# Last half-size FFN slab folded into the down-projection of the slab before it, with a new tail schedule on the tensor, vector and output queues

A Trainium2 kernel in raw Bass, reviewed for correctness before it was run.

## The reference

~~~python
import numpy as np
import jax
import jax.numpy as jnp
def _softmax(x, axis=-1):
    return jax.nn.softmax(x, axis=axis)
def _gelu(x):
    return jax.nn.gelu(x, approximate=True)
def _silu(x):
    return jax.nn.silu(x)
def _sigmoid(x):
    return jax.nn.sigmoid(x)
def _layernorm(x, axis=-1, eps=1e-05):
    m = jnp.mean(x, axis=axis, keepdims=True)
    v = jnp.var(x, axis=axis, keepdims=True)
    return (x - m) / jnp.sqrt(v + eps)
def _scatter_add(tgt, idx, src, axis=0):
    return tgt.at[idx].add(src)
def _segment_sum(src, seg, n):
    return jax.ops.segment_sum(src, seg, n)
kernel_name = 'mk_xattn_ffn_d1_seqx_r4_b0bbc6'
def setup_inputs(seed: int=0):
    np.random.seed(seed)
    _w = jnp.asarray
    def _rec_inputs():
        import jax
        import jax.numpy as jnp
        _rk = jax.random.key(seed)
        x = -0.000125 + 0.9999 * jax.random.normal(jax.random.fold_in(_rk, 1), (16, 128, 1024), jnp.float32)
        _lenS = 128 - jax.random.randint(jax.random.fold_in(_rk, 7), (16,), 0, max(1, 128 // 4) + 1, jnp.int32)
        _lenS2 = 128 - jax.random.randint(jax.random.fold_in(_rk, 8), (16,), 0, max(1, 128 // 4) + 1, jnp.int32)
        _ctx_4096P = jax.random.normal(jax.random.fold_in(_rk, 11), (16, 16, 1024), jnp.float32)
        _ctx_4096c = jax.random.dirichlet(jax.random.fold_in(_rk, 511), 0.3 * jnp.ones((16,), jnp.float32), (16, 128))
        _ctx_4096t = jnp.einsum('bsk,bkd->bsd', _ctx_4096c, _ctx_4096P)
        _ctx_4096t = _ctx_4096t * jax.lax.rsqrt(jnp.mean(jnp.square(_ctx_4096t)) + 1e-12) * 0.953939
        ctx_4096 = -1.52775e-05 + 0.999936 * (_ctx_4096t + 0.3 * jax.random.normal(jax.random.fold_in(_rk, 611), (16, 128, 1024), jnp.float32))
        return (x, ctx_4096)
    x, ctx_4096 = _rec_inputs()
    def _L0_xattn_setup():
        import jax, jax.numpy as jnp
        import numpy as np
        NUM_HEADS = 8
        def _proj(W, b, x):
            return jnp.einsum('oi,bil->bol', W, x) + b[:, None]
        key = jax.random.key(seed)
        ks = jax.random.split(key, 11)
        B, D, L = (16, 128, 1024)
        s = 1.0 / np.sqrt(D).astype(np.float32)
        return {'x_query': jax.random.normal(ks[0], (B, D, L), jnp.float32), 'x_key': jax.random.normal(ks[1], (B, D, L), jnp.float32), 'x_value': jax.random.normal(ks[2], (B, D, L), jnp.float32), 'Wq': jax.random.normal(ks[3], (D, D), jnp.float32) * s, 'bq': jax.random.normal(ks[4], (D,), jnp.float32) * 0.01, 'Wk': jax.random.normal(ks[5], (D, D), jnp.float32) * s, 'bk': jax.random.normal(ks[6], (D,), jnp.float32) * 0.01, 'Wv': jax.random.normal(ks[7], (D, D), jnp.float32) * s, 'bv': jax.random.normal(ks[8], (D,), jnp.float32) * 0.01, 'Wo': jax.random.normal(ks[9], (D, D), jnp.float32) * s, 'bo': jax.random.normal(ks[10], (D,), jnp.float32) * 0.01}
    _L0_xattn_all = _L0_xattn_setup()
    _L0_xattn_in = {k: v for k, v in _L0_xattn_all.items() if k in ('Wq', 'bq', 'Wk', 'bk', 'Wv', 'bv', 'Wo', 'bo')}
    del _L0_xattn_all
    def _L0_ffn_setup():
        import jax, jax.numpy as jnp
        import numpy as np
        GROUP = 64
        def dequant_q40(w, s, out_features, in_features):
            msb = w >> 4
            lsb = (w & 15 ^ 8) - 8
            g = jnp.concatenate([msb, lsb], axis=1).reshape(-1, GROUP)
            deq = g.astype(s.dtype) * s[:, None]
            return deq.reshape(out_features, in_features)
        key = jax.random.key(seed)
        ks = jax.random.split(key, 7)
        dim, hidden = (1024, 2752)
        B, S = (2, 512)
        def packed(k, din, dout):
            return jax.random.randint(k, (din * dout // GROUP // 2, GROUP), -128, 128, dtype=jnp.int32)
        def scales(k, din, dout):
            return (jax.random.uniform(k, (din * dout // GROUP,), dtype=jnp.float32) + 0.5) * 0.01
        x = jax.random.normal(ks[0], (B, S, dim), dtype=jnp.float32)
        w1 = packed(ks[1], dim, hidden)
        s1 = scales(ks[2], dim, hidden)
        w2 = packed(ks[3], hidden, dim)
        s2 = scales(ks[4], hidden, dim)
        w3 = packed(ks[5], dim, hidden)
        s3 = scales(ks[6], dim, hidden)
        return {'x': x, 'w1': w1, 's1': s1, 'w2': w2, 's2': s2, 'w3': w3, 's3': s3}
    _L0_ffn_all = _L0_ffn_setup()
    _L0_ffn_in = {k: v for k, v in _L0_ffn_all.items() if k in ('w1', 's1', 'w2', 's2', 'w3', 's3')}
    del _L0_ffn_all
    return {'x': x, 'ctx_4096': ctx_4096, 'L0_xattn_Wq': _L0_xattn_in['Wq'], 'L0_xattn_bq': _L0_xattn_in['bq'], 'L0_xattn_Wk': _L0_xattn_in['Wk'], 'L0_xattn_bk': _L0_xattn_in['bk'], 'L0_xattn_Wv': _L0_xattn_in['Wv'], 'L0_xattn_bv': _L0_xattn_in['bv'], 'L0_xattn_Wo': _L0_xattn_in['Wo'], 'L0_xattn_bo': _L0_xattn_in['bo'], 'L0_ffn_w1': _L0_ffn_in['w1'], 'L0_ffn_s1': _L0_ffn_in['s1'], 'L0_ffn_w2': _L0_ffn_in['w2'], 'L0_ffn_s2': _L0_ffn_in['s2'], 'L0_ffn_w3': _L0_ffn_in['w3'], 'L0_ffn_s3': _L0_ffn_in['s3']}
def reference(x, ctx_4096, L0_xattn_Wq, L0_xattn_bq, L0_xattn_Wk, L0_xattn_bk, L0_xattn_Wv, L0_xattn_bv, L0_xattn_Wo, L0_xattn_bo, L0_ffn_w1, L0_ffn_s1, L0_ffn_w2, L0_ffn_s2, L0_ffn_w3, L0_ffn_s3):
    import jax
    import jax.numpy as jnp
    def _L0_xattn_ref(x_query, x_key, x_value, Wq, bq, Wk, bk, Wv, bv, Wo, bo):
        import jax, jax.numpy as jnp
        import numpy as np
        NUM_HEADS = 8
        def _proj(W, b, x):
            return jnp.einsum('oi,bil->bol', W, x) + b[:, None]
        B, D, L = x_query.shape
        h = NUM_HEADS
        Lh = L // h
        q = _proj(Wq, bq, x_query)
        k = _proj(Wk, bk, x_key)
        v = _proj(Wv, bv, x_value)
        qh = q.reshape(B, D, h, Lh).transpose(2, 0, 1, 3)
        kh = k.reshape(B, D, h, Lh).transpose(2, 0, 1, 3)
        vh = v.reshape(B, D, h, Lh).transpose(2, 0, 1, 3)
        scale = 1.0 / jnp.sqrt(jnp.asarray(Lh, x_query.dtype))
        scores = jnp.einsum('hbdk,hbek->hbde', qh, kh) * scale
        p = jax.nn.softmax(scores, axis=-1)
        xh = jnp.einsum('hbde,hbek->hbdk', p, vh)
        x = xh.transpose(1, 2, 0, 3).reshape(B, D, L)
        return _proj(Wo, bo, x)
    def _L0_ffn_ref(x, w1, s1, w2, s2, w3, s3):
        import jax, jax.numpy as jnp
        import numpy as np
        GROUP = 64
        def dequant_q40(w, s, out_features, in_features):
            msb = w >> 4
            lsb = (w & 15 ^ 8) - 8
            g = jnp.concatenate([msb, lsb], axis=1).reshape(-1, GROUP)
            deq = g.astype(s.dtype) * s[:, None]
            return deq.reshape(out_features, in_features)
        dim = x.shape[-1]
        hidden = w1.shape[0] * w1.shape[1] * 2 // dim
        W1 = dequant_q40(w1, s1, hidden, dim)
        W3 = dequant_q40(w3, s3, hidden, dim)
        W2 = dequant_q40(w2, s2, dim, hidden)
        a = jnp.einsum('bsd,hd->bsh', x, W1)
        b = jnp.einsum('bsd,hd->bsh', x, W3)
        h = jax.nn.silu(a) * b
        return jnp.einsum('bsh,dh->bsd', h, W2)
    x = x + _L0_xattn_ref(_layernorm(x, axis=-1), ctx_4096, ctx_4096, L0_xattn_Wq, L0_xattn_bq, L0_xattn_Wk, L0_xattn_bk, L0_xattn_Wv, L0_xattn_bv, L0_xattn_Wo, L0_xattn_bo)
    x = x + _L0_ffn_ref(_layernorm(x, axis=-1), L0_ffn_w1, L0_ffn_s1, L0_ffn_w2, L0_ffn_s2, L0_ffn_w3, L0_ffn_s3)
    return x
_drawn_inputs = setup_inputs
def setup_inputs(seed=0):
    import zlib
    import numpy as np
    out = dict(_drawn_inputs(seed))
    spreads = {}
    factors = {'L0_xattn_bq': 8.0, 'L0_xattn_bk': 8.0, 'L0_xattn_bv': 36.294, 'L0_xattn_bo': 8.0}
    for name, (base, spread) in spreads.items():
        noise = np.random.default_rng([zlib.crc32(name.encode()), seed]).standard_normal(out[name].shape)
        drawn = base * np.exp(spread * noise) if base else spread * noise
        out[name] = jnp.asarray(drawn.astype(out[name].dtype))
    for name, factor in factors.items():
        out[name] = (out[name] * factor).astype(out[name].dtype)
    return out
~~~

## The kernel before

This version passed the check below.

Parts that the change does not touch are left out, as marked.

~~~python
import concourse.bass as bass
from concourse import mybir
from contextlib import ExitStack
def kernel_body(nc, x, ctx_in, wq, bq, wk, bk, wv, bv, wo, bo, w1, s1, w2, s2, w3, s3, out):
    fp32, fp16, i32 = mybir.dt.float32, mybir.dt.float16, mybir.dt.int32
    ALU, ACT, AX = mybir.AluOpType, mybir.ActivationFunctionType, mybir.AxisListType
    B, D, L = x.shape
    P = 128
    H = 8
    LH = L // H
    HH = H // 2
    HL = HH * LH
    G = 64
    F = w1.shape[0] * 2 * G // L
    NT = -(-F // P)
    LAST = F - (NT - 1) * P
    K = L // P
    T = B * D
    TW = 512
    TS = T // TW
    TOK = TW // P
    YG = TOK * L // 512
    GT = TS * YG
    ROWG = F // G
    MB = L // (2 * P)
    EPS = 1e-5
    SCALE = float(LH) ** -0.5
    XS = 10
    WS = 11
    HSH = 13
    TINY = 2.0 ** -40
    LAG = YG + 1
    WARM = 48
    with ExitStack() as stack:
        def sb(name, shape, dt):
            return stack.enter_context(nc.sbuf_tensor(name, shape, dt))
        def sem(name):
            return stack.enter_context(nc.semaphore(name))
        acc = sb("acc", [P, B, L], fp32)
        xT = sb("xT", [P, B, 2, K, D], fp16)
        shared = sb("shared", [P, 10 * L], fp32)
        w13_even = sb("w13_even", [P, 4 * L], fp16)
        raw = sb("raw", [P, 2, 12 * G], i32)
        q_int = sb("q_int", [P, 2, L], i32)
        w_nat16 = sb("w_nat16", [P, 2, 2, L], fp16)
        s1_sb = sb("s1_sb", [P, NT - 1, 2 * K], fp32)
        s3_sb = sb("s3_sb", [P, NT - 1, 2 * K], fp32)
        s31_sb = sb("s31_sb", [P, 2 * K], fp32)
        s2_sb = sb("s2_sb", [P, 2 * MB, ROWG + 1], fp32)
        ident = sb("ident", [P, P], fp32)
# ... lines 51 to 87 left out
        x2_16 = xT[:, B - 1].rearrange("p h k s -> p (h k s)")
        turned = xT[:, B - 2].rearrange("p h k s -> p (h k s)")
        x2_16_last = part(1, 1, fp16)
        w_nat = part(9, 1)
        h_hi = [part(0, 1, fp16), part(1, 1, fp16)]
        h_lo = [part(2, 1, fp16), part(3, 1, fp16)]
        silu_sb = [part(4, 1)[:, 0:TW], part(4, 1)[:, TW:2 * TW]]
        h32 = [part(5, 1)[:, 0:TW], part(5, 1)[:, TW:2 * TW]]
        w13 = [w13_even[:, :], part(6, 2, fp16)]
        w2T = [part(8, 1, fp16), part(9, 1, fp16)]
        def w13_at(slot, which, half):
            o = (2 * which + half) * L
            return w13[slot][:, o:o + L]
        def w2_at(slot, half, odd):
            return w2T[slot][:, half * L:(half + 1) * L].rearrange("p (m r c) -> p r m c", m=MB, r=2)[:, odd]
        bank = [stack.enter_context(nc.psum_tensor(f"bank{n}", [P, 512], fp32)) for n in range(8)]
        q_ps, k_ps, v_ps, s_ps = bank[0:2], bank[2:4], bank[4:6], bank[6:8]
        wop_ps, y_ps = bank[4:6], bank[2:4]
        a_ps, b_ps, o_ps, end_ps = [bank[0], bank[2]], [bank[1], bank[3]], bank[4:6], bank[6:8]
        s_scales = sem("s_scales")
        s_proj_in = sem("s_proj_in")
        s_bias_in = sem("s_bias_in")
        s_ident = sem("s_ident")
        s_projT = sem("s_projT")
        s_proj = sem("s_proj")
        s_bias = sem("s_bias")
        s_smax = sem("s_smax")
        s_smax31 = sem("s_smax31")
        s_smax_all = sem("s_smax_all")
        s_pow = sem("s_pow")
        s_sc = sem("s_sc")
        x_in = [sem("x_in0"), sem("x_in1")]
        c_in = [sem("c_in0"), sem("c_in1")]
        s_bn1, s_mv1, s_ln1, s_rstd1, s_xn = (sem(n) for n in ("s_bn1", "s_mv1", "s_ln1", "s_rstd1", "s_xn"))
        s_bn2, s_mv2, s_ln2, s_rstd2, s_x2 = (sem(n) for n in ("s_bn2", "s_mv2", "s_ln2", "s_rstd2", "s_x2"))
        s_nb1, s_nb2 = sem("s_nb1"), sem("s_nb2")
        s_q, s_k, s_v = sem("s_q"), sem("s_k"), sem("s_v")
# ... lines 125 to 128 left out
        s_rinv = sem("s_rinv")
        s_prob = sem("s_prob")
        s_wop = sem("s_wop")
        s_wope = sem("s_wope")
        s_att = sem("s_att")
        s_res = sem("s_res")
        s_xhi, s_xlo = sem("s_xhi"), sem("s_xlo")
        s_turned = sem("s_turned")
        s_xT = sem("s_xT")
        raw_in = [sem("raw_in0"), sem("raw_in1")]
        s_unp = sem("s_unp")
        s_wf, s_whi, s_wlo = sem("s_wf"), sem("s_whi"), sem("s_wlo")
        s_turn = sem("s_turn")
        w_in = [sem("w1_in"), sem("w3_in"), sem("w2_in")]
        s_ab = sem("s_ab")
        s_silu, s_h, s_hhi, s_hlo = sem("s_silu"), sem("s_h"), sem("s_hhi"), sem("s_hlo")
        s_y = sem("s_y")
        s_acc = sem("s_acc")
        s_y_end = sem("s_y_end")
        s_acc_end = sem("s_acc_end")
        s_out = sem("s_out")
        def after(eng, s, count):
            if not (type(count) is int and count <= 0):
                eng.wait_ge(s, count)
        def num(at):
            return 2 * at[0] + at[1]
        def nxt(at):
            return (at[0], 1) if at[1] == 0 else (at[0] + 1, 0)
        def prv(at):
            return (at[0], 0) if at[1] == 1 else (at[0] - 1, 1)
        END = ((NT - 1) // 2, 1)
        def ups(n):
            return min(GT, n * 4 // 3)
        def ends(n):
            return max(0, (n - LAG) * 4 // 3)
        def is_end(at):
            return type(at[0]) is int and at == END
        def mat(at, m):
            if is_end(at) and m == 2:
                return 3 * NT - 2, 0, (3 * NT - 2) // 2
            return 3 * num(at) + m, (3 * at[1] + m) % 2, 3 * at[0] + (3 * at[1] + m) // 2
        w1_rows = w1.rearrange("(h c) j -> h c j", c=K)
        w3_rows = w3.rearrange("(h c) j -> h c j", c=K)
        w2_rows = w2.rearrange("(m p r) j -> p m r j", p=P, r=ROWG)
        block = stack.enter_context(nc.Block())
        @block.sync
        def _(sp):
            def load_batch(at):
                b = num(at)
                after(sp, s_mv1, b - 1)
                sp.dma_start(acc[:, bass.ds(b, 1), :], x[bass.ds(b, 1)].rearrange("b s l -> s b l")).then_inc(x_in[at[1]], 16)
                after(sp, s_v, 2 * (b - 1))
                sp.dma_start(ctx[at[1]], ctx_in[bass.ds(b, 1)].rearrange("b s l -> s (b l)")).then_inc(c_in[at[1]], 16)
            def load_weights(at, m):
                n, slot, _ = mat(at, m)
# ... lines 184 to 186 left out
                if m < 2:
# ... lines 188 to 190 left out
                    if is_end(at):
                        for rows, w in ((d[0:LAST], w3_rows), (d[LAST:P], w1_rows)):
                            sp.dma_start(rows, w[i * P:F]).then_inc(raw_in[slot], 16)
                    else:
                        for c in (0, half):
                            sp.dma_start(d[:, c:c + half, :], src[bass.ds(i * P, P), c:c + half, :]).then_inc(raw_in[slot], 16)
                else:
                    d = dst.rearrange("p (m r j) -> p m r j", m=MB, r=3)
                    first = ROWG // 2 + i
                    sp.dma_start(d[:, :, 0:1, :], w2_rows[:, :, bass.ds(i, 1), :]).then_inc(raw_in[slot], 16)
                    if is_end(at):
                        sp.dma_start(d[:, :, 1:2, :], w2_rows[:, :, first:first + 1, :]).then_inc(raw_in[slot], 16)
                    else:
                        sp.dma_start(d[:, :, 1:3, :], w2_rows[:, :, bass.ds(first, 2), :]).then_inc(raw_in[slot], 16)
            load_batch((0, 0))
            with nc.allow_non_contiguous_dma(reason="biases and scales, once"):
                for row, b in ((bk_row, bk), (bq_row, bq)):
                    sp.dma_start(row[:, :], b.rearrange("(a o) -> a o", a=1).to_broadcast([P, P])).then_inc(s_bias_in, 16)
                for col, b in ((bv_col, bv), (bo_col, bo)):
                    sp.dma_start(col[:, :], b.rearrange("(o a) -> o a", a=1)).then_inc(s_bias_in, 16)
                load_batch((0, 1))
                full = (NT - 1) * P
                for s, s_sb, half in ((s1, s1_sb, slice(LAST, P)), (s3, s3_sb, slice(0, LAST))):
                    rows = s.rearrange("(h g) -> h g", g=2 * K)
                    sp.dma_start(s_sb[:, :, :], rows[0:full].rearrange("(i p) g -> p i g", p=P)).then_inc(s_scales, 16)
                    sp.dma_start(s31_sb[half, :], rows[full:F]).then_inc(s_scales, 16)
                pairs = s2.rearrange("(m p r k) -> m p r k", p=P, r=2, k=ROWG)
                for m in range(MB):
                    sp.dma_start(s2_sb[:, 2 * m:2 * m + 2, 0:ROWG], pairs[m]).then_inc(s_scales, 16)
            load_weights((0, 0), 0)
            load_weights((0, 0), 1)
            with sp.Fori(1, B // 2) as u:
                load_batch((u, 0))
                load_batch((u, 1))
            load_weights((0, 0), 2)
            with sp.Fori(0, (NT - 2) // 2) as u:
                for at in ((u, 1), (u + 1, 0)):
                    for m in range(3):
                        load_weights(at, m)
            load_weights(END, 0)
            load_weights(END, 2)
            with sp.Fori(0, B) as b:
                sp.wait_ge(s_acc_end, 2 * (b + 1))
                sp.dma_start(out[bass.ds(b, 1)].rearrange("b s l -> s b l"), acc[:, bass.ds(b, 1), :]).then_inc(s_out, 16)
            sp.wait_ge(s_out, 16 * B)
        @block.gpsimd
        def _(pool):
            nc.gpsimd.memset(neg_half[:, :], -0.5)
            nc.gpsimd.memset(ident16[:, :], 0.0).then_inc(s_ident, 1)
            nc.gpsimd.memset(ident[:, :], 0.0).then_inc(s_ident, 1)
            pool.wait_ge(s_ident, 2)
            for m in (ident, ident16):
                nc.gpsimd.affine_select(out=m[:, :], in_=m[:, :], compare_op=ALU.not_equal, fill=1.0, base=0,
                                        pattern=[[-1, P]], channel_multiplier=1).then_inc(s_ident, 1)
            def gate():
                nc.gpsimd.tensor_tensor(gate_pool[:, :], neg_half[:, :], neg_half[:, :], ALU.add)
            def rstd(b, s_ln, ln, s_rstd, r, s_nb, nb, s_used):
                pool.wait_ge(s_ln, 2 * (b + 1))
                after(pool, s_used, b)
                nc.gpsimd.tensor_tensor(r[:, :], ln[:, 1:2], neg_half[:, :], ALU.pow).then_inc(s_rstd, 1)
                pool.wait_ge(s_rstd, b + 1)
                nc.gpsimd.tensor_tensor(nb[:, :], ln[:, 0:1], r[:, :], ALU.mult).then_inc(s_nb, 1)
            def rstd_1(at):
                rstd(num(at), s_ln1, ln1, s_rstd1, rstd1, s_nb1, nb1, s_xn)
            def rstd_2(at):
                rstd(num(at), s_ln2, ln2, s_rstd2, rstd2, s_nb2, nb2, s_x2)
            def scale_prob(at):
                b = num(at)
                for hf in range(2):
                    pool.wait_ge(s_rinv, 2 * b + hf + 1)
                    p = prob[:, hf * HL:(hf + 1) * HL].rearrange("p (h e) -> p h e", h=HH)
                    r = rinv[:, hf * HH:(hf + 1) * HH].unsqueeze(2).to_broadcast([P, HH, LH])
                    nc.gpsimd.tensor_tensor(p, p, r, ALU.mult).then_inc(s_prob, 1)
            def x_low(at, last=False):
                b = num(at)
                pool.wait_ge(s_xhi, b + 1)
                dst = (x2_16_last if last else x2_16)[:, L:2 * L]
                hi = (x2_16_last if last else x2_16)[:, 0:L]
                nc.gpsimd.tensor_tensor(dst, x2, hi, ALU.subtract).then_inc(s_xlo, 1)
            def att_step(at, first=False, ahead=True, first_weights=False):
                if not first:
                    rstd_2(prv(at))
# ... lines 273 to 279 left out
            def normalise_scales():
                pool.wait_ge(s_pow, 8)
                every = slice(0, P)
                for done, (s_sb, rows, n) in enumerate((
                        (s1_sb[:, :, :], every, 0), (s3_sb[:, :, :], every, 1), (s2_sb[:, :, 0:ROWG], every, 2),
                        (s31_sb[0:LAST, :], slice(0, LAST), 1), (s31_sb[LAST:P, :], slice(LAST, P), 0))):
                    if rows != every:
                        pool.wait_ge(s_sc, done)
                    nc.gpsimd.tensor_scalar(s_sb, s_sb, winv[rows, n:n + 1], 1.0, ALU.mult, ALU.mult).then_inc(s_sc, 1)
                pool.wait_ge(s_sc, 5)
                nc.gpsimd.tensor_scalar(s2_sb[:, :, ROWG:ROWG + 1], s2_sb[:, :, ROWG - 1:ROWG], 1.0, 1.0, ALU.mult, ALU.mult).then_inc(s_sc, 1)
            def split(at, m):
                n, slot, _ = mat(at, m)
# ... lines 293 to 296 left out
                gate()
                nc.gpsimd.tensor_scalar(w_nat16[:, slot, 0, :], f, 1.0, 1.0, ALU.mult, ALU.mult).then_inc(s_whi, 1)
                pool.wait_ge(s_whi, n + 1)
                nc.gpsimd.tensor_tensor(w_nat16[:, slot, 1, :], f, w_nat16[:, slot, 0, :], ALU.subtract).then_inc(s_wlo, 1)
            def h_low(at, t):
# ... lines 302 to 304 left out
                nc.gpsimd.tensor_tensor(h_lo[at[1]][:, o:o + TW], h32[t % 2], h_hi[at[1]][:, o:o + TW],
                                        ALU.subtract).then_inc(s_hlo, 1)
            def ffn_step(at):
                for t in range(TS):
# ... lines 309 to 315 left out
            pool.wait_ge(s_smax, 5)
            nc.gpsimd.partition_all_reduce(smax_all[:, :], smax[:, :], P, bass.bass_isa.ReduceOp.max).then_inc(s_smax_all, 1)
            att_step((1, 0))
            normalise_scales()
# ... lines 320 to 345 left out
        def _(act):
# ... lines 347 to 363 left out
            def copy_wop(at):
                b = num(at)
                for hf in range(2):
                    act.wait_ge(s_wop, 2 * b + hf + 1)
                    after(act, s_att, 2 * b)
                    nc.scalar.activation(wop[:, hf * HL:(hf + 1) * HL], wop_ps[hf][:, :], ACT.Copy).then_inc(s_wope, 1)
            def x_high(at, last=False):
                b = num(at)
                act.wait_ge(s_x2, b + 1)
# ... lines 373 to 375 left out
            def turn_x(at, dst=turned, src=x2_16):
# ... lines 377 to 379 left out
                nc.scalar.sem_inc(s_turn, 1)
                act.dma_start(dst.rearrange("p (c s) -> p c s", s=D), src, transpose=True).then_inc(s_turned, 16)
            def place_xT(at):
                b = num(at)
# ... lines 384 to 411 left out
            def weight_slot(at, m):
# ... lines 413 to 422 left out
                act.dma_start(dst.rearrange("p (c r) -> p c r", r=P), w_nat16[:, slot, :, :].rearrange("p h l -> p (h l)"),
                              transpose=True).then_inc(w_in[m], 16)
            def silu(at, t):
                n = TS * num(at) + t
                act.wait_ge(s_ab, n + 1)
                after(act, s_h, n - 1)
                if is_end(at):
                    nc.scalar.activation(silu_sb[t % 2][0:LAST], a_ps[t % 2][LAST:P, :], ACT.Silu,
                                         scale=a_scale[LAST:P, 0:1]).then_inc(s_silu, 1)
                else:
                    nc.scalar.activation(silu_sb[t % 2], a_ps[t % 2][:, :], ACT.Silu, scale=a_scale[:, 0:1]).then_inc(s_silu, 1)
            def h_high(at, t):
                rows = slice(0, LAST if is_end(at) else P)
                act.wait_ge(s_h, TS * num(at) + t + 1)
                after(act, s_y, GT * (num(at) - 1))
                nc.scalar.activation(h_hi[at[1]][rows, t * TW:(t + 1) * TW], h32[t % 2][rows], ACT.Copy).then_inc(s_hhi, 1)
            def ffn_step(at):
                for t in range(TS):
# ... lines 441 to 449 left out
            for n in range(4):
                nc.scalar.activation(wT[:, n, :], bank[6][:, n * P:(n + 1) * P], ACT.Copy).then_inc(s_proj, 1)
            act.wait_ge(s_bias_in, 16 * 4)
            norm_1((0, 0))
# ... lines 454 to 494 left out
        def _(pe):
            def cols(n, w=P):
                return slice(n * w, (n + 1) * w)
            def project(at):
                b = num(at)
                pe.wait_ge(c_in[at[1]], 16 * (at[0] + 1))
                for hf in range(2):
                    after(pe, s_res, 2 * (b - 2) + hf + 1)
                    for h in range(HH):
                        mm = nc.tensor.matmul(k_ps[hf][:, cols(h)], ctx[at[1]][:, cols(hf * HH + h)], wT[:, 0, :], start=True, stop=True)
                    mm.then_inc(s_k, 1)
                for hf in range(2):
                    after(pe, s_ve, 2 * (b - 1) + hf + 1)
                    after(pe, s_wope, 2 * (b - 2) + hf + 1)
                    nc.tensor.matmul(v_ps[hf][:, :], wT[:, 1, :], ctx[at[1]][:, cols(hf, HL)], start=True, stop=True).then_inc(s_v, 1)
                pe.wait_ge(s_xn, b + 1)
                for hf in range(2):
                    for h in range(HH):
                        mm = nc.tensor.matmul(q_ps[hf][:, cols(h)], xn[:, cols(hf * HH + h)], wT[:, 2, :], start=True, stop=True)
                    mm.then_inc(s_q, 1)
            def scores(at):
                b = num(at)
                for hf in range(2):
# ... lines 518 to 520 left out
                    for h in range(HH):
                        c = cols(hf * HH + h)
                        mm = nc.tensor.matmul(s_ps[hf][:, cols(h)], qT[:, c], kT[:, c], start=True, stop=True)
                    mm.then_inc(s_score, 1)
            def wo_prob(at, last):
                b = num(at)
                for hf in range(2):
# ... lines 528 to 530 left out
                    for h in range(HH):
                        mm = nc.tensor.matmul(wop_ps[hf][:, cols(h)], prob[:, cols(hf * HH + h)], wT[:, 3, :], start=True, stop=True)
                    mm.then_inc(s_wop, 1)
            def attend(at, last, ps=y_ps):
                b = num(at)
                for hf in range(2):
# ... lines 537 to 540 left out
                    for h in range(HH):
                        c = cols(hf * HH + h)
                        mm = nc.tensor.matmul(ps[hf][:, cols(h)], wop[:, c], vbuf[at[1]][:, c], start=True, stop=True)
                    mm.then_inc(s_att, 1)
            def att_step(at, first=False):
                scores(at)
                project(nxt(at))
                wo_prob(at, last=False)
                attend(at, last=False)
            def product(dst, w_hi, w_lo, t, k):
                dst = dst[:, :].rearrange("p (b s) -> p b s", s=D)
                x_hi, x_lo = (xT[:, t * TOK:(t + 1) * TOK, half, k, :] for half in range(2))
                nc.tensor.matmul(dst, w_hi, x_hi, start=(k == 0), stop=False)
                nc.tensor.matmul(dst, w_hi, x_lo, start=False, stop=False)
                return nc.tensor.matmul(dst, w_lo, x_hi, start=False, stop=(k == K - 1))
            def gate_up(at, t, piece):
                n = TS * num(at) + t
                m, part_of = piece // 4, piece % 4
                dst = (a_ps, b_ps)[m][t % 2]
                if t == 0 and part_of == 0:
                    pe.wait_ge(w_in[m], 16 * (num(at) + 1))
                if piece == 0:
                    after(pe, s_h, n - 1)
                for k in range(2 * part_of, 2 * part_of + 2):
                    mm = product(dst, w13_at(at[1], m, 0)[:, cols(k)], w13_at(at[1], m, 1)[:, cols(k)], t, k)
                if piece == 7:
                    mm.then_inc(s_ab, 1)
            def down(at, t, g):
                n = GT * num(at) + YG * t + g
                if t == 0 and g == 0:
                    pe.wait_ge(w_in[2], 16 * (num(at) + 1))
                if g == 0:
                    pe.wait_ge(s_hlo, TS * num(at) + t + 1)
                after(pe, s_acc, n if t == g == 0 else n - 1)
                tok, odd = cols(t * TOK + g // 2), g % 2
                dst = o_ps[g % 2][:, :].rearrange("p (m c) -> p m c", m=MB)
                hi, lo = h_hi[at[1]], h_lo[at[1]]
                nc.tensor.matmul(dst, hi[:, tok], w2_at(at[1], 0, odd), start=True, stop=False)
                nc.tensor.matmul(dst, hi[:, tok], w2_at(at[1], 1, odd), start=False, stop=False)
                nc.tensor.matmul(dst, lo[:, tok], w2_at(at[1], 0, odd), start=False, stop=True).then_inc(s_y, 1)
            def gate_up_end(t, k):
                if t == 0 and k == 0:
                    pe.wait_ge(w_in[0], 16 * NT)
                if k == 0:
                    pe.wait_ge(s_h, TS * (NT - 1) + t - 1)
                mm = product(a_ps[t % 2], w13_at(1, 0, 0)[:, cols(k)], w13_at(1, 0, 1)[:, cols(k)], t, k)
                if k == K - 1:
                    mm.then_inc(s_ab, 1)
            def down_end(n):
                if n == 0:
                    pe.wait_ge(w_in[2], 16 * NT)
                if n % YG == 0:
                    pe.wait_ge(s_hlo, TS * (NT - 1) + n // YG + 1)
                after(pe, s_acc_end, n - 1)
                tok, odd = cols(n // 2), n % 2
                dst = end_ps[n % 2][:, :].rearrange("p (m c) -> p m c", m=MB)
                nc.tensor.matmul(dst, h_hi[1][:, tok], w2_at(1, 0, odd), start=True, stop=False)
                nc.tensor.matmul(dst, h_hi[1][0:LAST, tok], w2_at(1, 1, odd)[0:LAST], start=False, stop=True).then_inc(s_y_end, 1)
            def ffn_step(at):
                for t in range(TS):
                    for piece in range(8):
                        gate_up(at, t, piece)
                        down(prv(at), t, piece)
            def gate_up_all(at, t):
                pe.wait_ge(s_xT, 16 * min(TOK * (t + 1), B - 2))
                if t == TS - 1:
                    pe.wait_ge(s_turned, 16 * B)
                for piece in range(8):
                    gate_up(at, t, piece)
            pe.wait_ge(s_ident, 4)
            for n in range(WARM):
                nc.tensor.matmul(bank[7][:, cols(n % 4)], ident16[:, :], ident16[:, :], start=True, stop=True)
            pe.wait_ge(s_proj_in, 16 * 4)
            for n in range(4):
                nc.tensor.transpose(bank[6][:, cols(n)], w_nat[:, cols(n)], ident[:, :]).then_inc(s_projT, 1)
            pe.wait_ge(s_proj, 4)
            project((0, 0))
            att_step((0, 0), first=True)
            att_step((0, 1))
            with pe.Fori(1, B // 2 - 1) as u:
                att_step((u, 0))
                att_step((u, 1))
            last = B // 2 - 1
            att_step((last, 0))
            scores((last, 1))
            gate_up_all((0, 0), 0)
            wo_prob((last, 1), last=True)
            attend((last, 1), last=True, ps=bank[6:8])
            pe.wait_ge(s_res, 2 * (B - 1))
            gate_up_all((0, 0), 1)
            gate_up_all((0, 0), 2)
            gate_up_all((0, 0), 3)
            ffn_step((0, 1))
            with pe.Fori(1, NT // 2 - 1) as u:
                ffn_step((u, 0))
                ffn_step((u, 1))
            ffn_step((NT // 2 - 1, 0))
            for n in range(GT + 1):
                for piece in range(ups(n), ups(n + 1)):
                    gate_up_end(piece // YG, piece % YG)
                if n < GT:
                    down(prv(END), n // YG, n % YG)
                for group in range(ends(n), ends(n + 1)):
                    down_end(group)
        @block.vector
        def _(dve):
            def gate():
                nc.vector.memset(gate_dve[:, :], 0.0)
            def stats(b, src, st, mv, ln, s_bn, s_mv, s_ln, scale):
                gate()
                for hf in range(2):
                    nc.vector.bn_stats(st[:, hf, :], src[:, hf * 512:(hf + 1) * 512]).then_inc(s_bn, 1)
                dve.wait_ge(s_bn, 2 * (b + 1))
                gate()
                nc.vector.bn_aggr(mv[:, :], st[:, :, :]).then_inc(s_mv, 1)
                dve.wait_ge(s_mv, b + 1)
                nc.vector.tensor_scalar(ln[:, 0:1], mv[:, 0:1], -1.0, None, ALU.mult).then_inc(s_ln, 1)
                nc.vector.tensor_scalar(ln[:, 1:2], mv[:, 1:2], EPS, scale, ALU.add, ALU.mult).then_inc(s_ln, 1)
            def x_row(b):
                return acc[:, bass.ds(b, 1), :].rearrange("p a l -> p (a l)")
            def stats_1(at):
                b = num(at)
# ... lines 663 to 670 left out
            def copy_q(at, hf):
# ... lines 672 to 674 left out
                nc.vector.scalar_tensor_tensor(out=qT[:, hf * HL:(hf + 1) * HL].rearrange("p (h o) -> p h o", h=HH),
                                               in0=q_ps[hf][:, :].rearrange("p (h o) -> p h o", h=HH), scalar=SCALE,
                                               in1=bias, op0=ALU.mult, op1=ALU.add).then_inc(s_qe, 1)
            def copy_k(at, hf):
                b = num(at)
                dve.wait_ge(s_k, 2 * b + hf + 1)
                bias = bk_row[:, :].unsqueeze(1).to_broadcast([P, HH, P])
                nc.vector.tensor_tensor(kT[:, hf * HL:(hf + 1) * HL].rearrange("p (h o) -> p h o", h=HH),
                                        k_ps[hf][:, :].rearrange("p (h o) -> p h o", h=HH), bias, ALU.add).then_inc(s_ke, 1)
            def maxes(at):
                b = num(at)
                for hf in range(2):
                    dve.wait_ge(s_score, 2 * b + hf + 1)
                    after(dve, s_exp, H * b)
                    nc.vector.tensor_reduce(nmax[:, hf * HH:(hf + 1) * HH], s_ps[hf][:, :].rearrange("p (h e) -> p h e", h=HH),
                                            AX.X, ALU.max, negate=True).then_inc(s_nmax, 1)
            def invert(at, hf):
                b = num(at)
# ... lines 693 to 695 left out
            def residual(at, ps=y_ps):
                b = num(at)
                for hf in range(2):
# ... lines 699 to 701 left out
                    nc.vector.scalar_tensor_tensor(out=xs, in0=ps[hf][:, :], scalar=bo_col[:, 0:1], in1=xs,
                                                   op0=ALU.add, op1=ALU.add).then_inc(s_res, 1)
            def att_step(at, first=False, ahead=True, between=None):
                maxes(at)
                if not first:
# ... lines 707 to 738 left out
            def scale_weights(at, m):
# ... lines 740 to 750 left out
                dve.wait_ge(s_unp, n + 1)
                nc.vector.tensor_tensor(w, q, s, ALU.mult).then_inc(s_wf, 1)
            def weights(at, m):
                unpack(at, m)
                scale_weights(at, m)
            def make_h(at, t):
# ... lines 757 to 759 left out
                nc.vector.scalar_tensor_tensor(out=h32[t % 2], in0=b_ps[t % 2][:, :], scalar=h_scale[:, 0:1],
                                               in1=silu_sb[t % 2], op0=ALU.mult, op1=ALU.mult).then_inc(s_h, 1)
            def add_y(at, t, g):
                n = GT * num(at) + YG * t + g
                dve.wait_ge(s_y, n + 1)
                a = acc[:, t * TOK + g // 2, :].rearrange("p (m c r) -> p r m c", m=MB, r=2)[:, g % 2]
                y = o_ps[g % 2][:, :].rearrange("p (m c) -> p m c", m=MB)
                nc.vector.scalar_tensor_tensor(out=a, in0=y, scalar=y_scale[:, 0:1], in1=a,
                                               op0=ALU.mult, op1=ALU.add).then_inc(s_acc, 1)
            def make_h_end(t):
                n = TS * (NT - 1) + t
                dve.wait_ge(s_silu, n + 1)
                dve.wait_ge(s_hlo, n - 1)
                nc.vector.scalar_tensor_tensor(out=h32[t % 2][0:LAST], in0=a_ps[t % 2][0:LAST, :], scalar=h_scale[0:LAST, 0:1],
                                               in1=silu_sb[t % 2][0:LAST], op0=ALU.mult, op1=ALU.mult).then_inc(s_h, 1)
            def h_low_end(t):
                tok = slice(t * TW, (t + 1) * TW)
                dve.wait_ge(s_hhi, TS * (NT - 1) + t + 1)
                nc.vector.tensor_tensor(h_hi[1][LAST:P, tok], h32[t % 2][0:LAST], h_hi[1][0:LAST, tok],
                                        ALU.subtract).then_inc(s_hlo, 1)
            def add_y_end(n):
                dve.wait_ge(s_y_end, n + 1)
                a = acc[:, n // 2, :].rearrange("p (m c r) -> p r m c", m=MB, r=2)[:, n % 2]
                y = end_ps[n % 2][:, :].rearrange("p (m c) -> p m c", m=MB)
                nc.vector.scalar_tensor_tensor(out=a, in0=y, scalar=y_scale[:, 0:1], in1=a,
                                               op0=ALU.mult, op1=ALU.add).then_inc(s_acc_end, 1)
            def ffn_step(at):
                for t in range(TS):
                    if t < 3 and not (t == 1 and is_end(nxt(at))):
                        weights(nxt(at), t)
                    for g in range(YG):
                        add_y(prv(at), t, g)
                    make_h(at, t)
            def largest_scales():
                dve.wait_ge(s_scales, 16 * (4 + MB))
                for n, s_sb in enumerate((s1_sb[:, :, :], s3_sb[:, :, :])):
                    nc.vector.tensor_reduce(smax[:, n:n + 1], s_sb, AX.XY, ALU.max, apply_absolute_value=True).then_inc(s_smax, 1)
            def largest_scales_2():
                nc.vector.tensor_reduce(smax[:, 2:3], s2_sb[:, :, 0:ROWG], AX.XY, ALU.max, apply_absolute_value=True).then_inc(s_smax, 1)
                nc.vector.tensor_reduce(smax31[:, :], s31_sb[:, :], AX.X, ALU.max, apply_absolute_value=True).then_inc(s_smax31, 1)
                dve.wait_ge(s_smax31, 1)
                dve.wait_ge(s_smax, 3)
                for n, rows in ((0, slice(LAST, P)), (1, slice(0, LAST))):
                    nc.vector.tensor_tensor(smax[rows, n:n + 1], smax[rows, n:n + 1], smax31[rows, :], ALU.max).then_inc(s_smax, 1)
            def powers():
                dve.wait_ge(s_smax_all, 1)
                nc.vector.tensor_scalar(smax_all[:, :], smax_all[:, :], TINY, None, ALU.max).then_inc(s_pow, 1)
                dve.wait_ge(s_pow, 1)
                nc.vector.tensor_scalar(pow2[:, :].bitcast(i32), smax_all[:, :].bitcast(i32), 0x7F800000, None,
# ... lines 809 to 811 left out
                dve.wait_ge(s_pow, 3)
                nc.vector.tensor_scalar(a_scale[:, :], pow2[:, 0:1], 2.0 ** -(XS + WS), None, ALU.mult).then_inc(s_pow, 1)
                nc.vector.tensor_scalar(h_scale[:, :], winv[:, 0:1], 2.0 ** -(XS + WS + HSH), None, ALU.mult).then_inc(s_pow, 1)
                nc.vector.tensor_scalar(prod[:, :], pow2[:, 0:1], pow2[:, 1:2], 2.0 ** (HSH - WS), ALU.mult, ALU.mult).then_inc(s_pow, 1)
                dve.wait_ge(s_pow, 6)
                nc.vector.tensor_scalar(y_scale[:, :], prod[:, :], pow2[:, 2:3], None, ALU.mult).then_inc(s_pow, 1)
                nc.vector.tensor_scalar(winv[:, :], winv[:, :], 2.0 ** WS, None, ALU.mult).then_inc(s_pow, 1)
            def scale_first():
                dve.wait_ge(s_sc, 6)
                scale_weights((0, 0), 0)
            stats_1((0, 0))
            dve.wait_ge(s_bias_in, 16 * 4)
            nc.vector.tensor_scalar(bq_row[:, :], bq_row[:, :], SCALE, None, ALU.mult).then_inc(s_bias, 1)
            for hf in range(2):
                copy_k((0, 0), hf)
# ... lines 827 to 842 left out
            stats_2((last, 0))
            invert((last, 1), 0)
            invert((last, 1), 1)
            weights((0, 0), 2)
            residual((last, 1), ps=bank[6:8])
            stats_2((last, 1))
            make_h((0, 0), 0)
            weights((0, 1), 0)
            make_h((0, 0), 1)
            weights((0, 1), 1)
            make_h((0, 0), 2)
            weights((0, 1), 2)
            make_h((0, 0), 3)
            ffn_step((0, 1))
            with dve.Fori(1, NT // 2 - 1) as u:
                ffn_step((u, 0))
                ffn_step((u, 1))
            ffn_step((NT // 2 - 1, 0))
            for n in range(GT + 1):
                if n < GT:
                    add_y(prv(END), n // YG, n % YG)
                if n > 0 and ups(n) // YG > ups(n - 1) // YG:
                    h_low_end(ups(n) // YG - 1)
                for group in range(ends(n), ends(n + 1)):
                    add_y_end(group)
                if ups(n + 1) // YG > ups(n) // YG:
                    make_h_end(ups(n) // YG)
_INS = ['x', 'ctx_4096', 'L0_xattn_Wq', 'L0_xattn_bq', 'L0_xattn_Wk', 'L0_xattn_bk', 'L0_xattn_Wv', 'L0_xattn_bv',
        'L0_xattn_Wo', 'L0_xattn_bo', 'L0_ffn_w1', 'L0_ffn_s1', 'L0_ffn_w2', 'L0_ffn_s2', 'L0_ffn_w3', 'L0_ffn_s3']
def kernel(**inputs):
    import numpy as _np
    import concourse.bacc as _bacc
    from concourse import mybir as _mybir
    from concourse.bass_utils import run_bass_kernel_spmd as _run
    nc = _bacc.Bacc("TRN2", target_bir_lowering=False, num_devices=1)
    arrays, args = {}, []
    for name in _INS:
        a = _np.ascontiguousarray(inputs[name])
        arrays[f"in_{name}_dram"] = a
        args.append(nc.dram_tensor(f"in_{name}_dram", a.shape, _mybir.dt.from_np(a.dtype), kind="ExternalInput").ap())
    shape = inputs['x'].shape
    args.append(nc.dram_tensor("out_0_dram", shape, _mybir.dt.float32, kind="ExternalOutput").ap())
    kernel_body(nc, *args)
    r = _run(nc, [arrays], core_ids=[0])
    return r.results[0]["out_0_dram"]
~~~

## The change

The FFN hidden dimension of 2752 is 21 full slabs of 128 rows and one of 64. Previously the last slab had its own down-projection into its own PSUM banks and its own pass of adding into `acc`. Here its two matmuls join the accumulation group of slab 20 in `o_ps`, so 32 vector adds and the `s_y_end`/`s_acc_end` semaphores disappear. The tail is re-timed: gate/up of the last slab runs two token blocks ahead, and output batches leave on `s_acc`.

~~~diff
--- before.py
+++ after.py
@@ -28,9 +28,8 @@
     XS = 10
     WS = 11
     HSH = 13
     TINY = 2.0 ** -40
-    LAG = YG + 1
     WARM = 48
     with ExitStack() as stack:
         def sb(name, shape, dt):
             return stack.enter_context(nc.sbuf_tensor(name, shape, dt))
@@ -102,9 +101,9 @@
             return w2T[slot][:, half * L:(half + 1) * L].rearrange("p (m r c) -> p r m c", m=MB, r=2)[:, odd]
         bank = [stack.enter_context(nc.psum_tensor(f"bank{n}", [P, 512], fp32)) for n in range(8)]
         q_ps, k_ps, v_ps, s_ps = bank[0:2], bank[2:4], bank[4:6], bank[6:8]
         wop_ps, y_ps = bank[4:6], bank[2:4]
-        a_ps, b_ps, o_ps, end_ps = [bank[0], bank[2]], [bank[1], bank[3]], bank[4:6], bank[6:8]
+        a_ps, b_ps, o_ps = [bank[0], bank[2]], [bank[1], bank[3]], bank[4:6]
         s_scales = sem("s_scales")
         s_proj_in = sem("s_proj_in")
         s_bias_in = sem("s_bias_in")
         s_ident = sem("s_ident")
@@ -143,10 +142,8 @@
         s_ab = sem("s_ab")
         s_silu, s_h, s_hhi, s_hlo = sem("s_silu"), sem("s_h"), sem("s_hhi"), sem("s_hlo")
         s_y = sem("s_y")
         s_acc = sem("s_acc")
-        s_y_end = sem("s_y_end")
-        s_acc_end = sem("s_acc_end")
         s_out = sem("s_out")
         def after(eng, s, count):
             if not (type(count) is int and count <= 0):
                 eng.wait_ge(s, count)
@@ -156,12 +153,8 @@
             return (at[0], 1) if at[1] == 0 else (at[0] + 1, 0)
         def prv(at):
             return (at[0], 0) if at[1] == 1 else (at[0] - 1, 1)
         END = ((NT - 1) // 2, 1)
-        def ups(n):
-            return min(GT, n * 4 // 3)
-        def ends(n):
-            return max(0, (n - LAG) * 4 // 3)
         def is_end(at):
             return type(at[0]) is int and at == END
         def mat(at, m):
             if is_end(at) and m == 2:
@@ -229,9 +222,9 @@
                         load_weights(at, m)
             load_weights(END, 0)
             load_weights(END, 2)
             with sp.Fori(0, B) as b:
-                sp.wait_ge(s_acc_end, 2 * (b + 1))
+                sp.wait_ge(s_acc, 2 * b + GT * (NT - 2) + 2)
                 sp.dma_start(out[bass.ds(b, 1)].rearrange("b s l -> s b l"), acc[:, bass.ds(b, 1), :]).then_inc(s_out, 16)
             sp.wait_ge(s_out, 16 * B)
         @block.gpsimd
         def _(pool):
@@ -564,39 +557,35 @@
                 for k in range(2 * part_of, 2 * part_of + 2):
                     mm = product(dst, w13_at(at[1], m, 0)[:, cols(k)], w13_at(at[1], m, 1)[:, cols(k)], t, k)
                 if piece == 7:
                     mm.then_inc(s_ab, 1)
-            def down(at, t, g):
+            def down(at, t, g, and_last=False):
                 n = GT * num(at) + YG * t + g
                 if t == 0 and g == 0:
                     pe.wait_ge(w_in[2], 16 * (num(at) + 1))
                 if g == 0:
-                    pe.wait_ge(s_hlo, TS * num(at) + t + 1)
+                    pe.wait_ge(s_hlo, TS * (num(at) + and_last) + t + 1)
                 after(pe, s_acc, n if t == g == 0 else n - 1)
                 tok, odd = cols(t * TOK + g // 2), g % 2
                 dst = o_ps[g % 2][:, :].rearrange("p (m c) -> p m c", m=MB)
                 hi, lo = h_hi[at[1]], h_lo[at[1]]
                 nc.tensor.matmul(dst, hi[:, tok], w2_at(at[1], 0, odd), start=True, stop=False)
                 nc.tensor.matmul(dst, hi[:, tok], w2_at(at[1], 1, odd), start=False, stop=False)
-                nc.tensor.matmul(dst, lo[:, tok], w2_at(at[1], 0, odd), start=False, stop=True).then_inc(s_y, 1)
+                mm = nc.tensor.matmul(dst, lo[:, tok], w2_at(at[1], 0, odd), start=False, stop=not and_last)
+                if and_last:
+                    if t == 0 and g == 0:
+                        pe.wait_ge(w_in[2], 16 * NT)
+                    nc.tensor.matmul(dst, h_hi[1][:, tok], w2_at(1, 0, odd), start=False, stop=False)
+                    mm = nc.tensor.matmul(dst, h_hi[1][0:LAST, tok], w2_at(1, 1, odd)[0:LAST], start=False, stop=True)
+                mm.then_inc(s_y, 1)
             def gate_up_end(t, k):
                 if t == 0 and k == 0:
                     pe.wait_ge(w_in[0], 16 * NT)
                 if k == 0:
                     pe.wait_ge(s_h, TS * (NT - 1) + t - 1)
                 mm = product(a_ps[t % 2], w13_at(1, 0, 0)[:, cols(k)], w13_at(1, 0, 1)[:, cols(k)], t, k)
                 if k == K - 1:
                     mm.then_inc(s_ab, 1)
-            def down_end(n):
-                if n == 0:
-                    pe.wait_ge(w_in[2], 16 * NT)
-                if n % YG == 0:
-                    pe.wait_ge(s_hlo, TS * (NT - 1) + n // YG + 1)
-                after(pe, s_acc_end, n - 1)
-                tok, odd = cols(n // 2), n % 2
-                dst = end_ps[n % 2][:, :].rearrange("p (m c) -> p m c", m=MB)
-                nc.tensor.matmul(dst, h_hi[1][:, tok], w2_at(1, 0, odd), start=True, stop=False)
-                nc.tensor.matmul(dst, h_hi[1][0:LAST, tok], w2_at(1, 1, odd)[0:LAST], start=False, stop=True).then_inc(s_y_end, 1)
             def ffn_step(at):
                 for t in range(TS):
                     for piece in range(8):
                         gate_up(at, t, piece)
@@ -634,15 +623,14 @@
             with pe.Fori(1, NT // 2 - 1) as u:
                 ffn_step((u, 0))
                 ffn_step((u, 1))
             ffn_step((NT // 2 - 1, 0))
-            for n in range(GT + 1):
-                for piece in range(ups(n), ups(n + 1)):
-                    gate_up_end(piece // YG, piece % YG)
-                if n < GT:
-                    down(prv(END), n // YG, n % YG)
-                for group in range(ends(n), ends(n + 1)):
-                    down_end(group)
+            for t in range(TS + 2):
+                for piece in range(YG):
+                    if t < TS:
+                        gate_up_end(t, piece)
+                    if t >= 2:
+                        down(prv(END), t - 2, piece, and_last=True)
         @block.vector
         def _(dve):
             def gate():
                 nc.vector.memset(gate_dve[:, :], 0.0)
@@ -776,14 +764,8 @@
                 tok = slice(t * TW, (t + 1) * TW)
                 dve.wait_ge(s_hhi, TS * (NT - 1) + t + 1)
                 nc.vector.tensor_tensor(h_hi[1][LAST:P, tok], h32[t % 2][0:LAST], h_hi[1][0:LAST, tok],
                                         ALU.subtract).then_inc(s_hlo, 1)
-            def add_y_end(n):
-                dve.wait_ge(s_y_end, n + 1)
-                a = acc[:, n // 2, :].rearrange("p (m c r) -> p r m c", m=MB, r=2)[:, n % 2]
-                y = end_ps[n % 2][:, :].rearrange("p (m c) -> p m c", m=MB)
-                nc.vector.scalar_tensor_tensor(out=a, in0=y, scalar=y_scale[:, 0:1], in1=a,
-                                               op0=ALU.mult, op1=ALU.add).then_inc(s_acc_end, 1)
             def ffn_step(at):
                 for t in range(TS):
                     if t < 3 and not (t == 1 and is_end(nxt(at))):
                         weights(nxt(at), t)
@@ -857,17 +839,16 @@
             with dve.Fori(1, NT // 2 - 1) as u:
                 ffn_step((u, 0))
                 ffn_step((u, 1))
             ffn_step((NT // 2 - 1, 0))
-            for n in range(GT + 1):
-                if n < GT:
-                    add_y(prv(END), n // YG, n % YG)
-                if n > 0 and ups(n) // YG > ups(n - 1) // YG:
-                    h_low_end(ups(n) // YG - 1)
-                for group in range(ends(n), ends(n + 1)):
-                    add_y_end(group)
-                if ups(n + 1) // YG > ups(n) // YG:
-                    make_h_end(ups(n) // YG)
+            for t in range(TS + 2):
+                for g in range(YG):
+                    if g == 1 and 1 <= t <= TS:
+                        h_low_end(t - 1)
+                    if t >= 2:
+                        add_y(prv(END), t - 2, g)
+                if t < TS:
+                    make_h_end(t)
 _INS = ['x', 'ctx_4096', 'L0_xattn_Wq', 'L0_xattn_bq', 'L0_xattn_Wk', 'L0_xattn_bk', 'L0_xattn_Wv', 'L0_xattn_bv',
         'L0_xattn_Wo', 'L0_xattn_bo', 'L0_ffn_w1', 'L0_ffn_s1', 'L0_ffn_w2', 'L0_ffn_s2', 'L0_ffn_w3', 'L0_ffn_s3']
 def kernel(**inputs):
     import numpy as _np
~~~

## The check

The check is the build for the chip, then a run in the instruction-level simulator with its race detector on. The run must end, and the outputs must be finite and agree with the reference within bounds. The ways it can end:

A. it passes
B. a data race: two accesses to the same memory (SBUF, PSUM or DRAM) that nothing orders, a PSUM bank conflict among them
C. a semaphore race: a wait that different increments can meet, or an increment or clear that is not ordered with a wait and can change what the wait sees
D. deadlock or hang: instructions wait on each other for ever, whether the build finds the cycle, the simulator stops, or the run times out
E. NaN or inf turns up in an output or on the way
F. wrong values: finite, but they differ from the reference by more than the check allows
G. a read of memory that was never written or still holds another tile's data, or an access out of bounds
H. the build refuses the kernel: no space, an operand or instruction that the hardware rules do not allow, or a check of the builder such as low-precision accumulation
I. the chip stops the program with an error

## The review, before the run

Constants: NT=22, LAST=64, TS=4, YG=K=8, GT=32, END=(10,1). `prv(END)` is slab 20, in slot 0.

**Semaphore totals.** `s_y` and `s_acc` each receive 21·32 = 672 increments. In the tail, `add_y` waits for 641 to 672. The output loop waits for `2 * b + GT * (NT - 2) + 2`, which is 642 at b=0 and 672 at b=15. Group 2b+1 is the last to touch row b, so each batch leaves after its final add.

**Deadlock, engine by engine.**
- PE at t=0 and t=1 runs only `gate_up_end`, needing `s_h` ≥ 83 and 84, both from slab 20.
- DVE at t=0 does `make_h_end(0)`. At t=1 it does `h_low_end(0)`, then `make_h_end(1)`. None of these needs a tail `down`.
- PE at t=2 needs `s_h` ≥ 85, then `s_hlo` ≥ 85 and `s_acc` ≥ 640. All are already reachable.
- DVE at t=2 takes `add_y(0,0)`, then `h_low_end(1)`, which needs `s_hhi` ≥ 86. That follows `make_h_end(1)`, already issued.
- If ScalarE ran silu of block 2 before `h_high` of block 1, `down` group 3 would block. The old schedule would also have hung under that order, since `h_low_end(0)` at n=6 preceded the adds needed to finish gate/up of block 1. So the omitted ScalarE tail must alternate.
- Blocks 2 and 3 repeat the pattern: PE's t=5 wait for 88 is met by `h_low_end(3)` at DVE's t=4.

**PSUM.** The group is five matmuls into one bank, with `start=True` on the first and `stop=True` only on the last. The interleaved `gate_up_end` uses banks 0 and 2, `o_ps` banks 4 and 5. `after(pe, s_acc, ... n - 1)` frees a bank two groups later. `a_ps` is reused only after `s_h` ≥ 83+t. No bank is shared in flight.

**Operands of the joined matmuls.** `h_hi[1]` block t is written by ScalarE (rows 0–63) and DVE (rows 64–127). DVE waits on `s_hhi` and increments `s_hlo`; PE waits for 85+t, which covers both writers and slab 20's `h_lo`. Overwriting slab 19's `h_hi[1]` is guarded by `after(act, s_y, GT * (num(at) - 1))` = 640. `w2T[1]` is covered by `pe.wait_ge(w_in[2], 16 * NT)` before its first read.

**`h32` reuse.** `make_h_end(2)` waits for `s_hlo` ≥ 85, and DVE has already seen `s_hhi` ≥ 85, so both readers of the buffer are done.

**Least trusted place: `s_hlo`.** The pool supplies increments 1–84, DVE 85–88. In the visible code nothing orders pool's 84th before DVE's first, so `make_h_end(1)`, waiting for 84, could in principle be met by DVE's own increment. The previous version has the same relation: `h_low_end(0)` sat at n=6, with only 83 awaited. By time, the pool's subtract ends about 3 µs after `s_ab` 84, while 24 matmuls of 512 columns (about 5 µs), silu, `make_h_end` and `h_high` precede DVE's increment. PE's own waits for 81 to 84 are replaced by 85 and above.

**`w_in[2]`.** The 336 wait now runs later, perhaps after the END transpose has landed. The threshold is monotone and the 352 wait follows.

**Values.** Both contributions used `y_scale` and the same `(m c)` layout before, so one scaled add equals two apart from rounding. `product` and `h_low_end` are unchanged.

**Build.** `num(at) + and_last` adds a Python False to a loop expression. A bool is an int, so this should act as +0. No visible line still uses `ups`, `ends`, `LAG`, `end_ps` or the removed semaphores. The omitted lines cannot be inspected.

Chances: A 0.86, B 0.03, C 0.04, D 0.03, E 0.005, F 0.01, G 0.01, H 0.015, I 0.

Forecast: A.

## The result

The version failed with a semaphore race.

~~~text
SemaphoreRace: DVE (I-5164) waits for semaphore $161 s_hlo >= 84, which can be met by Pool (I-664) (incremented it to 84) and also by DVE (I-5161) (incremented it to 85): on hardware the wait may pass after either.
~~~

## The repair

A later version passed the same check. Against the failing version:

~~~diff
--- before.py
+++ after.py
@@ -135,18 +135,19 @@
         s_turned = sem("s_turned")
         s_xT = sem("s_xT")
         raw_in = [sem("raw_in0"), sem("raw_in1")]
         s_unp = sem("s_unp")
         s_wf, s_whi, s_wlo = sem("s_wf"), sem("s_whi"), sem("s_wlo")
         s_turn = sem("s_turn")
         w_in = [sem("w1_in"), sem("w3_in"), sem("w2_in")]
         s_ab = sem("s_ab")
         s_silu, s_h, s_hhi, s_hlo = sem("s_silu"), sem("s_h"), sem("s_hhi"), sem("s_hlo")
+        s_hlo_end = sem("s_hlo_end")
         s_y = sem("s_y")
         s_acc = sem("s_acc")
         s_out = sem("s_out")
         def after(eng, s, count):
             if not (type(count) is int and count <= 0):
                 eng.wait_ge(s, count)
         def num(at):
             return 2 * at[0] + at[1]
         def nxt(at):
@@ -557,19 +558,21 @@
                 for k in range(2 * part_of, 2 * part_of + 2):
                     mm = product(dst, w13_at(at[1], m, 0)[:, cols(k)], w13_at(at[1], m, 1)[:, cols(k)], t, k)
                 if piece == 7:
                     mm.then_inc(s_ab, 1)
             def down(at, t, g, and_last=False):
                 n = GT * num(at) + YG * t + g
                 if t == 0 and g == 0:
                     pe.wait_ge(w_in[2], 16 * (num(at) + 1))
                 if g == 0:
-                    pe.wait_ge(s_hlo, TS * (num(at) + and_last) + t + 1)
+                    pe.wait_ge(s_hlo, TS * num(at) + t + 1)
+                    if and_last:
+                        pe.wait_ge(s_hlo_end, t + 1)
                 after(pe, s_acc, n if t == g == 0 else n - 1)
                 tok, odd = cols(t * TOK + g // 2), g % 2
                 dst = o_ps[g % 2][:, :].rearrange("p (m c) -> p m c", m=MB)
                 hi, lo = h_hi[at[1]], h_lo[at[1]]
                 nc.tensor.matmul(dst, hi[:, tok], w2_at(at[1], 0, odd), start=True, stop=False)
                 nc.tensor.matmul(dst, hi[:, tok], w2_at(at[1], 1, odd), start=False, stop=False)
                 mm = nc.tensor.matmul(dst, lo[:, tok], w2_at(at[1], 0, odd), start=False, stop=not and_last)
                 if and_last:
                     if t == 0 and g == 0:
@@ -751,26 +754,26 @@
                 n = GT * num(at) + YG * t + g
                 dve.wait_ge(s_y, n + 1)
                 a = acc[:, t * TOK + g // 2, :].rearrange("p (m c r) -> p r m c", m=MB, r=2)[:, g % 2]
                 y = o_ps[g % 2][:, :].rearrange("p (m c) -> p m c", m=MB)
                 nc.vector.scalar_tensor_tensor(out=a, in0=y, scalar=y_scale[:, 0:1], in1=a,
                                                op0=ALU.mult, op1=ALU.add).then_inc(s_acc, 1)
             def make_h_end(t):
                 n = TS * (NT - 1) + t
                 dve.wait_ge(s_silu, n + 1)
-                dve.wait_ge(s_hlo, n - 1)
+                dve.wait_ge(*((s_hlo, n - 1) if t < 2 else (s_hlo_end, t - 1)))
                 nc.vector.scalar_tensor_tensor(out=h32[t % 2][0:LAST], in0=a_ps[t % 2][0:LAST, :], scalar=h_scale[0:LAST, 0:1],
                                                in1=silu_sb[t % 2][0:LAST], op0=ALU.mult, op1=ALU.mult).then_inc(s_h, 1)
             def h_low_end(t):
                 tok = slice(t * TW, (t + 1) * TW)
                 dve.wait_ge(s_hhi, TS * (NT - 1) + t + 1)
                 nc.vector.tensor_tensor(h_hi[1][LAST:P, tok], h32[t % 2][0:LAST], h_hi[1][0:LAST, tok],
-                                        ALU.subtract).then_inc(s_hlo, 1)
+                                        ALU.subtract).then_inc(s_hlo_end, 1)
             def ffn_step(at):
                 for t in range(TS):
                     if t < 3 and not (t == 1 and is_end(nxt(at))):
                         weights(nxt(at), t)
                     for g in range(YG):
                         add_y(prv(at), t, g)
                     make_h(at, t)
             def largest_scales():
                 dve.wait_ge(s_scales, 16 * (4 + MB))
~~~

## Which parts matter

Each of these was run through the same check:

- only the part of the repair at lines 144 to 144 (from `s_y = sem("s_y")`) of the failing version: failed with a semaphore race, as before
- the repair without its part at lines 566 to 566 (from `pe.wait_ge(s_hlo, TS * (num(at) + and_last) + t + 1)`) of the failing version: deadlocked ("DeadlockException: Deadlock detected! / simulate(): machine quiescent with 14 timeline(s) still parked — deadlock: /   core 0 I-1336: parked on SemWait { wait: SyncWait { sync_type: semaphore, id: 157, ant_name: Some("s_ab"), wait_mode: sem_ge_imm, wait_value: Some(87), wait_reg: None }, receive_overhead_ns: 4 }")
- the repair without its part at lines 760 to 760 (from `dve.wait_ge(s_hlo, n - 1)`) of the failing version: deadlocked ("DeadlockException: Deadlock detected! / simulate(): machine quiescent with 50 timeline(s) still parked — deadlock: /   core 0 I-1339: parked on SemWait { wait: SyncWait { sync_type: semaphore, id: 159, ant_name: Some("s_h"), wait_mode: sem_ge_imm, wait_value: Some(87), wait_reg: None }, receive_overhead_ns: 4 }")
- the repair without its part at lines 767 to 767 (from `ALU.subtract).then_inc(s_hlo, 1)`) of the failing version: failed with a semaphore race, as before

## Why

The wait that races is in `make_h_end`: `dve.wait_ge(s_hlo, n - 1)` with `n = TS * (NT - 1) + t`. With TS=4 and NT=22 it asks for 83, 84, 85 and 86 at t=0 to 3. Only t=1 gives the 84 of the message.

Two engines increment `s_hlo`. Pool's `h_low` does so once per token block of slabs 0 to 20, which makes 84. DVE's `h_low_end` does so four times more. Pool's 84th belongs to slab 20, block 3, and reads `h32[1]`. The wait at t=1 protects that buffer, because `make_h_end(1)` overwrites rows 0 to 63 of it.

The new DVE tail runs in this order:
- `make_h_end(0)` at t=0 waits for 83, so Pool has made at least 83 increments.
- `h_low_end(0)` at t=1, g=1 increments `s_hlo`. It waits only for `s_hhi` ≥ 85.
- `make_h_end(1)` at the end of t=1 waits for 84.

Of the visible waits leading to that DVE increment, none asks for Pool's 84th. If DVE's increment lands first, 83 + 1 = 84 and the wait passes while Pool may still be reading `h32[1]`. In the simulated run Pool came first (84) and DVE second (85). The detector reports that either could meet the wait.

The version before had the same semaphore and the same formula, but an ordering that the change deleted. There `h_low_end(0)` stood at n=6 and `make_h_end(1)` at n=11. Between them, `ends(9)` = 0 and `ends(10)` = 1 place group 0 at n=9. PE's `down_end(0)` waited for `TS * (NT - 1) + n // YG + 1` = 85, and DVE's `add_y_end(0)` waited for `s_y_end` ≥ 1.

At that moment DVE had made one increment, and its next, `h_low_end(1)`, stood at n=12. Reaching 85 therefore needed all 84 of Pool's, and DVE knew this before n=11. In the new loop PE's 85 wait is in `down` at t=2, and DVE first learns of it at `add_y` of t=2, after `make_h_end(1)`. That covers the waits at t=2 and t=3, but not the one at t=1.

The repair gives DVE's increments a semaphore of their own. The deciding line is `ALU.subtract).then_inc(s_hlo_end, 1)`: the repair without it fails with the race as before. With it, only Pool increments `s_hlo`, so 84 has one meaning. This is a cure, not a silencing.

The other parts follow from it:
- The declaration alone leaves the race.
- Without the PE part, `down` at t=2 waits for `s_hlo` ≥ 85, a count that now stops at 84. `gate_up_end(2, 7)`, which would raise `s_ab` to 87, stands later in PE's order. That fits the parked wait for `s_ab` ≥ 87.
- Without the `make_h_end` part, DVE stops at `make_h_end(2)` on `s_hlo` ≥ 85. Only that instruction would bring `s_h` to 87, which fits the parked wait for `s_h` ≥ 87.

No part of the repair is idle. A DVE wait for `s_hlo` ≥ 84 placed before `h_low_end(0)` should also order the two (not run).

The account of why the earlier version was clean comes from counting its code. No run restored only that ordering. The deadlock output prints one parked instruction per run, so where the other engines stood is read from the code.

## On a chip

It could do harm: by the code, if Pool's subtract for slab 20, block 3 were still running when DVE's increment landed, `make_h_end(1)` could overwrite `h32[1]` under it and spoil `h_lo`. The Trainium skill's architecture page says that engines run in parallel and synchronise only through semaphores. Nothing shown says how often Pool would be that late; in the simulated run it incremented first.

## The review in hindsight

The review named the exact cause, "`make_h_end(1)`, waiting for 84, could in principle be met by DVE's own increment", then gave C 0.04 and forecast A.

The step that went wrong is "The previous version has the same relation: `h_low_end(0)` sat at n=6, with only 83 awaited." It compared the increment's position but did not walk from n=6 to the waiter at n=11. Group 0 of `add_y_end` falls at n=9, behind PE's `down_end(0)` wait for 85. Both functions are deleted in the diff, so the lost ordering could be read there.

The second ground, "By time, the pool's subtract ends about 3 µs after `s_ab` 84", is an estimate of duration. It is not a wait. The check asks whether different increments can meet one wait, and the review had already written that nothing visible orders the two. They were unordered in the version before as well; there the wait itself came after both.

## What to carry to other kernels

When two engines increment one semaphore, ask of every wait whether the count can be reached with the wrong engine's increment; a likely order in time does not answer it. When a change deletes a wait or a semaphore, list what each deleted wait also proved about other counters, and check which later waits leaned on it. A separate semaphore for DVE's increments removed the question here, but then every wait whose count included the moved increments must move too: the repair deadlocked when either the PE wait or the `make_h_end` wait was left as it was.
